# A change to a kernel

A Trainium2 kernel in raw Bass for eight cores. Each change is traced through the code before it is run; then its result is given, and at the end why.

## The inputs

From the reference program:

~~~python
kernel_name = 'mk_prb_d1_jaxref_1024_1404c6'
def setup_inputs(seed: int = 0):
    np.random.seed(seed)
    _w = jnp.asarray
    def _L0_attn_setup():
        import jax, jax.numpy as jnp
        import numpy as np
        D_MODEL = 1024
        N_HEADS = 16
        D_LATENT = 256
        HEAD_DIM = D_MODEL // N_HEADS
        def apply_rope(x):
            B, T, H, D = x.shape
            inv_freq = 1.0 / 10000.0 ** (jnp.arange(0, D, 2, dtype=jnp.float32) / D)
            t = jnp.arange(T, dtype=jnp.float32)
            freqs = t[:, None] * inv_freq[None, :]
            sin_f = jnp.sin(freqs)[None, :, None, :]
            cos_f = jnp.cos(freqs)[None, :, None, :]
            x1, x2 = jnp.split(x, 2, axis=-1)
            return jnp.concatenate([x1 * cos_f - x2 * sin_f, x1 * sin_f + x2 * cos_f], axis=-1)
        key = jax.random.key(seed)
        ks = jax.random.split(key, 10)
        B, T = (4, 4096)
        s = lambda fan_in: 1.0 / np.sqrt(fan_in)
        return {'x': jax.random.normal(ks[0], (B, T, D_MODEL), dtype=jnp.float32), 'Wq': jax.random.normal(ks[1], (D_MODEL, D_MODEL), dtype=jnp.float32) * s(D_MODEL), 'bq': jnp.zeros((D_MODEL,), jnp.float32), 'Wdown': jax.random.normal(ks[2], (D_MODEL, D_LATENT), dtype=jnp.float32) * s(D_MODEL), 'bdown': jnp.zeros((D_LATENT,), jnp.float32), 'Wup': jax.random.normal(ks[3], (D_LATENT, 2 * D_MODEL), dtype=jnp.float32) * s(D_LATENT), 'bup': jnp.zeros((2 * D_MODEL,), jnp.float32), 'Wout': jax.random.normal(ks[4], (D_MODEL, D_MODEL), dtype=jnp.float32) * s(D_MODEL), 'bout': jnp.zeros((D_MODEL,), jnp.float32)}
    _L0_attn_in = _L0_attn_setup()
    def _L0_ffn_setup():
        import jax, jax.numpy as jnp
        import numpy as np
        B, S, D, E = (2, 2048, 1024, 8)
        key = jax.random.key(seed)
        ks = jax.random.split(key, 5)
        x = jax.random.normal(ks[0], (B, S, D), dtype=jnp.float32)
        router_w = jax.random.normal(ks[1], (E, D), dtype=jnp.float32) * 0.02
        router_b = jnp.zeros((E,), dtype=jnp.float32)
        expert_w = jax.random.normal(ks[2], (E, D, D), dtype=jnp.float32) * 0.02
        expert_b = jnp.zeros((E, D), dtype=jnp.float32)
        return {'x': x, 'router_w': router_w, 'router_b': router_b, 'expert_w': expert_w, 'expert_b': expert_b}
    _L0_ffn_in = _L0_ffn_setup()
    _d = {
        "L0_attn_x": _L0_attn_in["x"],
        "L0_attn_Wq": _L0_attn_in["Wq"],
        "L0_attn_bq": _L0_attn_in["bq"],
        "L0_attn_Wdown": _L0_attn_in["Wdown"],
        "L0_attn_bdown": _L0_attn_in["bdown"],
        "L0_attn_Wup": _L0_attn_in["Wup"],
        "L0_attn_bup": _L0_attn_in["bup"],
        "L0_attn_Wout": _L0_attn_in["Wout"],
        "L0_attn_bout": _L0_attn_in["bout"],
        "L0_ffn_router_w": _L0_ffn_in["router_w"],
        "L0_ffn_router_b": _L0_ffn_in["router_b"],
        "L0_ffn_expert_w": _L0_ffn_in["expert_w"],
        "L0_ffn_expert_b": _L0_ffn_in["expert_b"],
    }
    _x0 = _d["L0_attn_x"]
    _d["L0_attn_x"] = jax.random.normal(jax.random.fold_in(jax.random.key(seed), 1), (8, 4096, 1024), dtype=_x0.dtype)
    del _x0
    return _d
~~~

## The kernel

This version passes the check below. Parts that the changes do not touch are left out, as marked.

~~~python
import numpy as np
import concourse.bass as bass
import concourse.mybir as mybir
from concourse.bass_utils import run_bass_kernel_spmd
F32 = mybir.dt.float32
BF16 = mybir.dt.bfloat16
I32 = mybir.dt.int32
AF = mybir.ActivationFunctionType
ALU = mybir.AluOpType
AX = mybir.AxisListType
NCORES = 8
T_ALL = 4096
TOK = 256
NT = T_ALL // TOK
NTILE = 39
EROWS = 4096
TABROWS = 8 * EROWS + 128
def build_core():
    nc = bass.Bass("TRN2", target_bir_lowering=False)
    def din(name, shape, dt=F32):
        return nc.dram_tensor(name, shape, dt, kind="ExternalInput").ap()
    x_d = din("x", [T_ALL, 1024])
    xT_d = din("xT", [NT, 128, 2048])
    wq_d = din("wq", [4, 128, 2048])
    wdn_d = din("wdn", [128, 2048])
    wk_d = din("wk", [128, 2048])
    wv_d = din("wv", [128, 2048])
    wo_d = din("wo", [2, 128, 4096])
    exw_d = din("exw", [16, 128, 4096])
    rwT_d = din("rwT", [128, 256])
    bq_d = din("bq", [128, 8])
    bk_d = din("bk", [128, 8])
    bv_d = din("bv", [128, 8])
    bdn_d = din("bdn", [128, 2])
    exb_d = din("exb", [8, 1024])
    bo_d = din("bo", [1, 1024])
    rb_d = din("rb", [128, 8])
    out_d = nc.dram_tensor("out", [T_ALL + 256, 1024], F32, kind="ExternalOutput").ap()
    xs_d = nc.dram_tensor("xs", [T_ALL + 1, 1024], BF16).ap()
    tab_d = nc.dram_tensor("tab", [TABROWS, 2], I32).ap()
    EXP0 = 16512
    cur = [EXP0 + 8 * 16384]
    def at(name, shape, dt, offset):
        return nc.alloc_sbuf_tensor_at(name, shape, dt, offset=offset)
    def new(name, shape, dt):
        n = 1
        for s in shape[1:]:
            n *= s
        n *= 2 if dt == BF16 else 4
        o = cur[0]
        cur[0] += (n + 31) // 32 * 32
        assert cur[0] <= 229368, cur[0]
        return at(name, shape, dt, o)
    def hi(c):
        return EXP0 + 8192 * c + 4096
    wx = [at("wx%d" % c, [128, 4096], BF16, EXP0 + 8192 * c) for c in range(16)]
    x0b = [at("x0b%d" % g, [128, 1024], F32, hi(g)) for g in range(2)]
    xT = [at("xT%d" % r, [128, 1024], F32, hi(2 + r)) for r in range(2)]
    wq = [at("wq%d" % b, [128, 2048], BF16, hi(4 + b)) for b in range(4)]
    wk = at("wk_sb", [128, 2048], BF16, hi(8))
    wv = at("wv_sb", [128, 2048], BF16, hi(9))
    wdn = at("wdn_sb", [128, 2048], BF16, hi(10))
    xnT = at("xnT", [128, 2048], BF16, hi(11))
    xn = at("xn", [128, 2048], BF16, hi(12))
    x1b = [at("x1b%d" % g, [128, 1024], F32, hi(13 + g)) for g in range(2)]
    M0 = hi(15)
# ... lines 67 to 76 left out
    tri8 = at("tri8", [128, 64], F32, M0 + 2976)
    wo = new("wo_sb", [128, 8192], BF16)
    x2b = [new("x2b%d" % g, [128, 1024], F32) for g in range(2)]
    x3b = [new("x3b%d" % g, [128, 1024], F32) for g in range(2)]
# ... lines 81 to 89 left out
    lat = new("lat", [128, 512], BF16)
    exb9 = new("exb9", [128, 1024], BF16)
    idbf = new("idbf", [128, 128], BF16)
    umat = new("umat", [128, 128], BF16)
# ... lines 94 to 133 left out
    par39 = new("par39", [128, NTILE], F32)
    idf = new("idf", [128, NTILE], F32)
    gate = new("gate", [128, NTILE], F32)
    idxg = new("idxg", [128, NTILE], I32)
    idxs = new("idxs", [128, NTILE], I32)
    fill = at("fill", [128, 512], I32, sf_off(nc, sf))
    OT0 = sf_off(nc, oT[0])
    irow = at("irow", [128, 128], F32, OT0)
    onesf = at("onesf", [128, 128], F32, OT0 + 512)
    c32 = at("c32", [128, 32], F32, OT0 + 1536)
    jm = at("jm", [128, 128], F32, OT0 + 1664)
    je = at("je", [128, 32], F32, OT0 + 2176)
    rsum = at("rsum", [128, 8], F32, OT0 + 2304)
    dif8 = at("dif8", [128, 64], F32, OT0 + 2560)
    pr8 = at("pr8", [128, 128], F32, OT0 + 2816)
    QS0 = sf_off(nc, qs)
    KS0 = sf_off(nc, ks)
    VS0 = sf_off(nc, vs)
    NG = 6
    xga = [at("xga%d" % b, [128, 1024], BF16, hi(11) + 2048 * b) for b in range(2)]
    xg = [at("xg%d" % b, [128, 1024], BF16, (QS0 if b < 3 else VS0) + 2048 * (b % 3))
          for b in range(NG)]
    xgT = [at("xgT%d" % b, [128, 1024], BF16, KS0 + 2048 * b) for b in range(2)]
    mrow = new("mrow", [64, 256], I32)
    midf = at("midf", [64, 128], F32, M0 + 1280)
    mgf = at("mgf", [64, 128], F32, M0 + 1792)
    X2O = sf_off(nc, x2b[0])
    yb = [at("y%d" % b, [128, 1024], F32, X2O + 4096 * b) for b in range(4)]
    meta_f = meta[:].bitcast(F32)
    mrow_f = mrow[:].bitcast(F32)
    from contextlib import ExitStack
    with ExitStack() as st:
        e = st.enter_context
        ps = e(nc.psum_tensor("ps", [128, 4096], F32))
        ps_bf = ps[:].bitcast(BF16)
        def sem(n):
            return e(nc.semaphore(n))
        g_const = sem("g_const")
        d_x = [sem("d_x%d" % b) for b in range(4)]
        d_o = [sem("d_o%d" % b) for b in range(4)]
        d_xt0 = sem("d_xt0")
        d_xt = sem("d_xt")
        d_xs = sem("d_xs")
        d_zero = sem("d_zero")
        d_xq = sem("d_xq")
        d_xk = sem("d_xk")
        d_xv = sem("d_xv")
        d_small = sem("d_small")
        d_rw = sem("d_rw")
        d_exb = sem("d_exb")
        d_wdn = sem("d_wdn")
        d_wq = [sem("d_wq%d" % b) for b in range(4)]
        d_wk = sem("d_wk")
        d_wv = sem("d_wv")
        d_wo = sem("d_wo")
        d_elo = sem("d_elo")
        d_ehi = sem("d_ehi")
        d_tab = sem("d_tab")
        d_scat = sem("d_scat")
        d_meta = sem("d_meta")
        d_ga = [sem("d_ga%d" % b) for b in range(2)]
        d_g = [sem("d_g%d" % b) for b in range(NG)]
        d_y = [sem("d_y%d" % b) for b in range(4)]
        p_rw = sem("p_rw")
        p_lat = sem("p_lat")
        p_gt = sem("p_gt")
        p_q = sem("p_q")
        p_av = sem("p_av")
        p_k = sem("p_k")
        p_v = sem("p_v")
        p_xt = sem("p_xt")
        p_rp = sem("p_rp")
        p_s = sem("p_s")
        p_vt = sem("p_vt")
        p_lg = sem("p_lg")
        p_rk = sem("p_rk")
        p_op = sem("p_op")
        p_meta = sem("p_meta")
        p_gx = sem("p_gx")
        p_y = sem("p_y")
        a_lat = sem("a_lat")
        a_rstd = sem("a_rstd")
        a_ava = sem("a_ava")
        a_avb = sem("a_avb")
        a_apply = sem("a_apply")
        a_v = sem("a_v")
        a_rp = sem("a_rp")
        a_exp = sem("a_exp")
        a_vst = sem("a_vst")
        a_gexp = sem("a_gexp")
# ... lines 224 to 240 left out
        v_idx = sem("v_idx")
        v_y = sem("v_y")
        block = e(nc.Block())
        def re(a, pat, **kw):
            return a.rearrange(pat, **kw)
        def bank(b, n=512):
            return ps[:, 512 * b:512 * b + n]
        LG0 = 7 * 512 + 256
# ... lines 249 to 251 left out
        def blocks(t):
            return re(t[:], "p (s c t) -> p s c t", s=7, c=8)
        @block.gpsimd
        def _(gpsimd):
            def iota(out, pat, base=0, cm=0):
                return gpsimd.iota(out, pat, base=base, channel_multiplier=cm,
                                   allow_small_or_imprecise_dtypes=True)
            def wload(dst, src, s):
                gpsimd.dma_start(out=dst, in_=src).then_inc(s, 16)
# ... lines 261 to 275 left out
            gpsimd.drain()
            gpsimd.iota(fl[:, :, 0], [[0, 2], [1, 128]], base=T_ALL,
                        channel_multiplier=0)
            gpsimd.drain().then_inc(g_const, 1)
# ... lines 280 to 285 left out
            for r in range(2):
                wload(wo[:, 4096 * r:4096 * r + 4096], wo_d[r], d_wo)
            gpsimd.wait_ge(v_const, 1)
            wload(exb9[0:8, :], exb_d, d_exb)
            wload(exb9[8:9, :], bo_d, d_exb)
            def elo(c):
                wload(wx[c][:, 0:2048], exw_d[c][:, 0:2048], d_elo)
            def ehi(c):
                wload(wx[c][:, 2048:4096], exw_d[c][:, 2048:4096], d_ehi)
            def scatter(i):
                gpsimd.wait_ge(v_slot, i + 1)
                for g in range(2):
                    c = 2 * i + g
                    gpsimd.indirect_dma_start(
                        out=tab_d[:, :],
                        out_offset=bass.IndirectOffsetOnAxis(ap=sloti[:, c:c + 1], axis=0),
                        in_=meta[:, 2 * c:2 * c + 2], in_offset=None).then_inc(d_scat, 16)
            def gather(j):
                dst = xga[j] if j < 2 else xg[(j - 2) % NG]
                s = d_ga[j] if j < 2 else d_g[(j - 2) % NG]
                gpsimd.indirect_dma_start(
                    out=dst[:], out_offset=None, in_=xs_d[:, :],
                    in_offset=bass.IndirectOffsetOnAxis(ap=idxg[:, j:j + 1], axis=0),
                ).then_inc(s, 16)
            gpsimd.wait_ge(d_tab, 32)
            for i in range(NT):
                scatter(i)
                if i >= 1:
                    gpsimd.wait_ge(d_xv, 32 * (i + 1))
                if 1 <= i <= 13:
                    elo(i - 1)
                if 11 <= i <= 13:
                    elo(i + 2)
                if i == NT - 2:
                    gpsimd.wait_ge(d_o[0], 32 * 4)
                    ehi(0)
                    ehi(1)
                    gpsimd.wait_ge(p_rp, NT)
                    ehi(2)
                    ehi(3)
                    gpsimd.wait_ge(d_xs, 16 * NT)
                    ehi(12)
            gpsimd.wait_ge(d_scat, 32 * NT)
            gpsimd.wait_ge(v_tab, 1)
            gpsimd.indirect_dma_start(
                out=mrow[0:NTILE, :], out_offset=None,
                in_=re(tab_d, "(t p) two -> t (p two)", p=128),
                in_offset=bass.IndirectOffsetOnAxis(ap=rowi[0:NTILE, 0:1], axis=0),
            ).then_inc(d_meta, 16)
            gpsimd.wait_ge(p_lat, NT)
            ehi(10)
            gpsimd.wait_ge(d_o[1], 32 * 4)
            ehi(13)
            ehi(14)
            gpsimd.wait_ge(d_zero, 16)
            gpsimd.wait_ge(v_idx, 1)
            gpsimd.wait_ge(p_q, 4 * NT)
            gather(0)
            gather(1)
            ehi(4)
            ehi(5)
            gpsimd.wait_ge(p_s, 2 * NT)
            for j in range(2, 5):
                gather(j)
            gpsimd.wait_ge(p_v, 2 * NT)
            for c in range(6, 10):
                ehi(c)
            gpsimd.wait_ge(p_vt, 2 * NT)
            for j in range(5, 8):
                gather(j)
            gpsimd.wait_ge(p_meta, 1)
            ehi(15)
            gpsimd.wait_ge(p_gx, 2)
            ehi(11)
            for j in range(NTILE):
                if j >= 2 and j + NG < NTILE:
                    gpsimd.wait_ge(p_gx, j + 1)
                    gather(j + NG)
                gpsimd.wait_ge(v_y, j + 1)
                if j == 0:
                    for b in range(2, 4):
                        gpsimd.wait_ge(d_o[b], 32 * 4)
                if j >= 2:
                    gpsimd.wait_ge(d_y[(j - 2) % 4], 16 * ((j - 2) // 4 + 1))
                gpsimd.indirect_dma_start(
                    out=out_d[:, :],
                    out_offset=bass.IndirectOffsetOnAxis(ap=idxs[:, j:j + 1], axis=0),
                    in_=yb[j % 4][:], in_offset=None,
                    compute_op=ALU.add).then_inc(d_y[j % 4], 16)
            for b in range(4):
                gpsimd.wait_ge(d_y[b], 16 * ((NTILE - 1 - b) // 4 + 1))
        @block.vector
        def _(vector):
            tt = vector.tensor_tensor
            vector.memset(onesb[:], 1.0)
            vector.memset(onesf[:], 1.0 / 1024.0)
            vector.memset(epsc[:], 1e-5)
            vector.memset(tabi[:], 0)
            vector.memset(exb9[:], 0.0)
            vector.memset(ghT[:], 0.0)
            for b in range(3):
                vector.memset(ghx[b][:], 0.0)
            vector.drain()
            for b in range(3):
                vector.memset(re(ghx[b][:], "p (g c) -> p g c", g=2)[:, :, 8:9], 1.0)
            vector.drain().then_inc(v_const, 1)
            vector.wait_ge(g_const, 1)
            vector.tensor_scalar(out=idbf[:], in0=irow[:], scalar1=icol[:, 0:1],
                                 scalar2=None, op0=ALU.is_equal)
            vector.tensor_scalar(out=utri[:], in0=irow[:], scalar1=icol[:, 0:1],
                                 scalar2=None, op0=ALU.is_gt)
            vector.tensor_scalar(out=c32[:], in0=c32[:], scalar1=icol[:, 0:1],
                                 scalar2=None, op0=ALU.is_equal)
            vector.tensor_scalar(out=umat[:], in0=jm[:], scalar1=icol[:, 0:1],
                                 scalar2=None, op0=ALU.is_equal)
            vector.tensor_scalar(out=emat[:], in0=je[:], scalar1=icol[:, 0:1],
                                 scalar2=-1.0e9, op0=ALU.is_equal, op1=ALU.mult)
            vector.tensor_scalar(out=tri8[:], in0=dif8[:], scalar1=0.0,
                                 scalar2=None, op0=ALU.is_ge)
            vector.tensor_copy(out=par39[:], in_=pr8[:, 0:NTILE])
            vector.tensor_scalar(out=id32[:], in0=irow[0:64, 0:64], scalar1=icol[0:64, 0:1],
                                 scalar2=None, op0=ALU.is_equal)
            vector.drain()
            vector.tensor_reduce(out=sel[:], in_=re(c32[:], "p (c e) -> p e c", c=4),
                                 axis=AX.X, op=ALU.add)
            vector.drain().then_inc(v_const, 1)
            def stats_half(i, g):
                if g == 0:
                    vector.wait_ge(d_x[i % 4], 32 * (i // 4 + 1))
                for s in range(2):
                    vector.bn_stats(out=stats[:, 12 * g + 6 * s:12 * g + 6 * s + 6],
                                    in_=xb[i % 4][g][:, 512 * s:512 * s + 512])
            def stats_aggr():
                vector.drain()
                for g in range(2):
                    vector.bn_aggr(out=mv[:, 2 * g:2 * g + 2],
                                   in_=stats[:, 12 * g:12 * g + 12])
                vector.drain().then_inc(v_stats, 1)
            def neg_mean(i):
                vector.wait_ge(a_rstd, i + 1)
                vector.scalar_tensor_tensor(
                    out=negb[:], in0=re(mv[:], "p (g two) -> p g two", two=2)[:, :, 0],
                    scalar=-1.0, in1=rinv[:], op0=ALU.mult,
                    op1=ALU.mult).then_inc(v_negb, 1)
            def xnt_evac(i):
                for g in range(2):
                    vector.wait_ge(p_xt, 2 * i + g + 1)
                    vector.tensor_copy(
                        out=re(xnT[:], "p (k t) -> p k t", k=8)[:, :, 128 * g:128 * g + 128],
                        in_=re(ps_bf[:, 1024 * g:1024 * (1 + g)],
                               "p (k t) -> p k t", k=8)).then_inc(v_xt, 1)
            def routing1(i):
                l3 = re(lg[:], "p (g e) -> p g e", g=2)
                v3 = re(val[:], "p (g e) -> p g e", g=2)
                vector.wait_ge(p_lg, i + 1)
                tt(out=l3, in0=re(ps[:, LG0:LG0 + 16], "p (g e) -> p g e", g=2),
                   in1=rinv[:].unsqueeze(2).broadcast_to([128, 2, 8]), op=ALU.mult)
                vector.drain()
                tt(out=l3, in0=l3, in1=rbt[:].unsqueeze(1).broadcast_to([128, 2, 8]),
                   op=ALU.add)
                vector.drain()
                vector.tensor_reduce(out=mxl[:], in_=l3, axis=AX.X, op=ALU.max)
                vector.drain()
                tt(out=l3, in0=l3, in1=mxl[:].unsqueeze(2).broadcast_to([128, 2, 8]),
                   op=ALU.subtract)
                vector.drain().then_inc(v_lg, 1)
                vector.scalar_tensor_tensor(out=val[:], in0=lg[:], scalar=0.0, in1=w8[:],
                                            op0=ALU.is_ge, op1=ALU.mult)
                vector.drain()
                vector.tensor_reduce(out=vm[:], in_=v3, axis=AX.X, op=ALU.max)
                vector.drain()
                tt(out=re(oh[:], "p (g e) -> p g e", g=2), in0=v3,
                   in1=vm[:].unsqueeze(2).broadcast_to([128, 2, 8]), op=ALU.is_equal)
                vector.drain().then_inc(v_oh, 1)
            def routing2(i):
                t3 = re(t1[:], "p (g e) -> p g e", g=2)
                o3 = re(oh[:], "p (g e) -> p g e", g=2)
                gate = re(meta_f, "p (c two) -> p c two", two=2)[:, 2 * i:2 * i + 2, 1]
                vector.wait_ge(p_rk, i + 1)
                tt(out=t3, in0=re(ps[:, RK0:RK0 + 16], "p (g e) -> p g e", g=2),
                   in1=base[:].unsqueeze(1).broadcast_to([128, 2, 8]), op=ALU.add)
                vector.wait_ge(a_gexp, i + 1)
                vector.tensor_reduce(out=den[:], in_=re(gex[:], "p (g e) -> p g e", g=2),
                                     axis=AX.X, op=ALU.add)
                vector.drain()
                tt(out=t3, in0=t3, in1=o3, op=ALU.mult)
                vector.reciprocal(out=gate, in_=den[:])
                tt(out=base[:], in0=base[:], in1=ps[:, TOT0:TOT0 + 8], op=ALU.add)
                vector.drain()
                vector.tensor_reduce(out=slotf[:], in_=t3, axis=AX.X, op=ALU.add)
                if i >= 3:
                    vector.wait_ge(p_gt, i - 2)
                tt(out=re(ghx[i % 3][:], "p (g c) -> p g c", g=2)[:, :, 0:8], in0=o3,
                   in1=gate.unsqueeze(2).broadcast_to([128, 2, 8]), op=ALU.mult)
                vector.drain()
                vector.tensor_copy(out=sloti[:, 2 * i:2 * i + 2], in_=slotf[:])
                vector.drain().then_inc(v_slot, 1)
            def proj_evac(b, dst, bias):
                d4 = re(blocks(dst)[:, 0:7:2, 2 * b:2 * b + 2, :], "p s c t -> p c s t")
                return tt(out=d4,
                          in0=re(bank(b), "p (c s t) -> p c s t", c=2, s=4),
                          in1=bias[:, 2 * b:2 * b + 2].unsqueeze(2).unsqueeze(3)
                          .broadcast_to([128, 2, 4, 64]), op=ALU.add)
            def sm1(i, h):
                s3 = re(bank(h), "p (o c) -> p o c", c=32)
                vector.wait_ge(p_s, 2 * i + h + 1)
                vector.tensor_reduce(out=mx16[h][:], in_=s3, axis=AX.X, op=ALU.max)
                vector.drain()
                if i == 0 and h == 0:
                    vector.wait_ge(d_tab, 32)
                if 2 * i + h >= 1:
                    vector.wait_ge(a_exp, 2 * i + h)
                tt(out=re(sf[:], "p (o c) -> p o c", c=32), in0=s3,
                   in1=mx16[h][:].unsqueeze(2).broadcast_to([128, 16, 32]),
                   op=ALU.subtract).then_inc(v_sub, 1)
            def sm2(i, h):
                p3 = re(pe[h][:], "p (o c) -> p o c", c=32)
                vector.wait_ge(a_exp, 2 * i + h + 1)
                vector.tensor_reduce(out=s16[:], in_=p3, axis=AX.X, op=ALU.add)
                vector.drain()
                vector.reciprocal(out=r16[:], in_=s16[:])
                vector.drain()
                tt(out=p3, in0=p3, in1=r16[:].unsqueeze(2).broadcast_to([128, 16, 32]),
                   op=ALU.mult)
                vector.drain()
                if i > 0:
                    vector.wait_ge(p_av, 2 * (i - 1) + h + 1)
                vector.transpose(out=pT[h][:], in_=pe[h][:]).then_inc(v_pt, 1)
            OPB = [[3, 2], [6, 4]]
            def op_evac(i, h, n):
                xs_ = xb[i % 4][h][:, 512 * n:512 * n + 512]
                ob = OPB[h][n] if i < NT - 1 else 2 * h + n
                vector.wait_ge(p_op, 4 * i + 2 * h + n + 1)
                tt(out=xs_, in0=bank(ob), in1=xs_, op=ALU.add).then_inc(v_op, 1)
            def tile_table():
                tm = re(tmpt[:, 0:256], "p (e m) -> p e m", e=8)
                vector.tensor_scalar(out=n8[:], in0=w8[:, 0:8], scalar1=-8.0,
                                     scalar2=float(EROWS), op0=ALU.add, op1=ALU.mult)
                vector.drain()
                tt(out=n8[:], in0=base[:], in1=n8[:], op=ALU.add)
                vector.drain()
                tt(out=tm, in0=n8[:].unsqueeze(2).broadcast_to([128, 8, 32]),
                   in1=i128[:].unsqueeze(1).broadcast_to([128, 8, 32]), op=ALU.is_gt)
                vector.drain()
                vector.tensor_reduce(out=tl8[:], in_=tm, axis=AX.X, op=ALU.add)
                vector.drain()
                vector.tensor_scalar(out=tl8[:], in0=tl8[:], scalar1=1.0, scalar2=None,
                                     op0=ALU.max)
                vector.drain()
                t8 = re(tmpt[:, 0:64], "p (e f) -> p e f", e=8)
                tt(out=t8, in0=tl8[:].unsqueeze(1).broadcast_to([128, 8, 8]),
                   in1=re(tri8[:], "p (e f) -> p e f", e=8), op=ALU.mult)
                vector.drain()
                vector.tensor_reduce(out=ce8[:], in_=t8, axis=AX.X, op=ALU.add)
                vector.drain()
                vector.tensor_scalar(out=gec[:], in0=ce8[:], scalar1=icol[:, 0:1],
                                     scalar2=None, op0=ALU.is_le)
                tj = re(tmpt[0:1, 0:8 * NTILE], "p (j e) -> p j e", e=8)
                tt(out=tj, in0=iota39[0:1, :].unsqueeze(2).broadcast_to([1, NTILE, 8]),
                   in1=ce8[0:1, :].unsqueeze(1).broadcast_to([1, NTILE, 8]), op=ALU.is_ge)
                vector.drain()
                vector.tensor_reduce(out=ejc[:], in_=gec[:], axis=AX.X, op=ALU.add)
                vector.tensor_reduce(out=ej[0:1, :], in_=tj, axis=AX.X, op=ALU.add)
                vector.drain()
                tt(out=gec[:], in0=gec[:], in1=tl8[:], op=ALU.mult)
                vector.tensor_scalar(out=tabi[0:1, 0:NTILE], in0=ej[0:1, :], scalar1=7.0,
                                     scalar2=512.0, op0=ALU.min, op1=ALU.mult)
                vector.drain()
                vector.tensor_reduce(out=csc[:], in_=gec[:], axis=AX.X, op=ALU.add)
                vector.drain()
                tt(out=csc[:], in0=icol[:], in1=csc[:], op=ALU.subtract)
                vector.drain()
                vector.scalar_tensor_tensor(out=csc[:], in0=ejc[:], scalar=32.0,
                                            in1=csc[:], op0=ALU.mult, op1=ALU.add)
                vector.drain()
                vector.tensor_scalar(out=rowi[:], in0=csc[:], scalar1=256.0, scalar2=None,
                                     op0=ALU.min)
                vector.drain().then_inc(v_tab, 1)
            def meta_rows():
                vector.wait_ge(d_meta, 16)
                mr = re(mrow[0:NTILE, :], "p (t two) -> p t two", two=2)
                mf = re(mrow_f[0:NTILE, :], "p (t two) -> p t two", two=2)
                vector.tensor_copy(out=midf[0:NTILE, :], in_=mr[:, :, 0])
                vector.tensor_copy(out=mgf[0:NTILE, :], in_=mf[:, :, 1])
                vector.drain().then_inc(v_meta, 1)
            def meta_cols():
                vector.wait_ge(p_meta, 1)
                vector.tensor_copy(out=idf[:], in_=ps[:, 3584:3584 + NTILE])
                vector.tensor_copy(out=gate[:], in_=ps[:, 3648:3648 + NTILE])
                vector.drain()
                vector.tensor_scalar(out=idxg[:], in0=idf[:], scalar1=float(T_ALL),
                                     scalar2=None, op0=ALU.min)
                vector.scalar_tensor_tensor(out=cs[:], in0=idf[:], scalar=float(T_ALL),
                                            in1=par39[:], op0=ALU.is_ge, op1=ALU.mult)
                vector.drain()
                tt(out=idxs[:], in0=idf[:], in1=cs[:], op=ALU.add)
                vector.drain().then_inc(v_idx, 1)
            def y_evac(j):
                vector.wait_ge(p_y, j + 1)
                if j == 0:
                    vector.wait_ge(d_o[2], 32 * 4)
                if j == 2:
                    vector.wait_ge(d_o[3], 32 * 4)
                if j >= 4:
                    vector.wait_ge(d_y[j % 4], 16 * (j // 4))
                vector.tensor_scalar(out=yb[j % 4][:], in0=bank(2 * (j % 3), 1024),
                                     scalar1=gate[:, j:j + 1], scalar2=None,
                                     op0=ALU.mult).then_inc(v_y, 1)
            stats_half(0, 0)
            stats_half(0, 1)
            stats_aggr()
            r3 = re(rT[:], "p (k e) -> p k e", k=8)[:, :, 0:8]
            vector.wait_ge(d_rw, 16)
            vector.tensor_reduce(out=rsum[:], in_=re(r3, "p k e -> p e k"),
                                 axis=AX.X, op=ALU.add).then_inc(v_rw, 1)
            neg_mean(0)
            vector.wait_ge(p_rw, 1)
            tt(out=r3, in0=r3, in1=ps[:, 1536:1544].unsqueeze(1).broadcast_to([128, 8, 8]),
               op=ALU.subtract).then_inc(v_rw, 1)
            xnt_evac(0)
            vector.wait_ge(d_small, 16 * 5)
            routing1(0)
            for i in range(NT + 1):
                if i > 0:
                    vector.wait_ge(p_gt, i)
                    vector.tensor_copy(out=ghT[0:32, :],
                                       in_=ps_bf[0:32, GT0:GT0 + 256]).then_inc(v_ght, 1)
                if i < NT:
                    for b in range(4):
                        vector.wait_ge(p_q, 4 * i + b + 1)
                        proj_evac(b, qs, bq).then_inc(v_q, 1)
                        if b == 0:
                            routing2(i)
                    if i == 0:
                        stats_half(1, 0)
# ... lines 621 to 627 left out
                    if i + 1 < NT:
                        xnt_evac(i + 1)
                    else:
                        tile_table()
                    if i + 2 < NT:
# ... lines 633 to 636 left out
                        op_evac(i - 1, 0, 0)
                    if i + 1 < NT:
                        routing1(i + 1)
                    if i > 0:
                        op_evac(i - 1, 0, 1)
                    sm1(i, 0)
                    sm1(i, 1)
                    if i + 2 < NT:
                        neg_mean(i + 2)
                    if i == NT - 1:
                        meta_rows()
                    if i > 0:
                        op_evac(i - 1, 1, 0)
                    if i == NT - 1:
                        meta_cols()
                    if i > 0:
                        op_evac(i - 1, 1, 1)
                    sm2(i, 0)
                    sm2(i, 1)
                else:
                    y_evac(0)
                    y_evac(1)
                    for h in range(2):
                        for n in range(2):
                            op_evac(i - 1, h, n)
            for j in range(2, NTILE):
                y_evac(j)
        @block.scalar
        def _(scalar):
            def rstd(i):
                scalar.wait_ge(v_stats, i + 1)
                scalar.activation(out=lnv[:],
                                  in_=re(mv[:], "p (g two) -> p g two", two=2)[:, :, 1],
                                  func=AF.Ln, bias=epsc[:, 0:1])
                scalar.drain()
                if i > 0:
                    scalar.wait_ge(v_oh, i)
                scalar.activation(out=rinv[:], in_=lnv[:], func=AF.Exp,
                                  scale=-0.5).then_inc(a_rstd, 1)
            def apply(i):
                scalar.wait_ge(v_negb, i + 1)
                if i > 0:
                    scalar.wait_ge(p_xt, 2 * i)
                    scalar.wait_ge(d_xs, 16 * i)
                for g in range(2):
                    scalar.activation(out=xn[:, 1024 * g:1024 * g + 1024],
                                      in_=xb[i % 4][g][:],
                                      func=AF.Identity, scale=rinv[:, g:g + 1],
                                      bias=negb[:, g:g + 1]).then_inc(a_apply, 1)
            def rp_evac(i):
                scalar.wait_ge(p_rp, i + 1)
                if i > 0:
                    scalar.wait_ge(p_lg, i)
                scalar.copy(out=rp[:], in_=bank(2, 256)).then_inc(a_rp, 1)
            def gate_exp(i):
                scalar.wait_ge(v_lg, i + 1)
                if i > 0:
                    scalar.wait_ge(v_slot, i)
                scalar.activation(out=gex[:], in_=lg[:], func=AF.Exp).then_inc(a_gexp, 1)
            def gx_evac(j):
                scalar.wait_ge(p_gx, j + 1)
                if j >= 2:
                    scalar.wait_ge(p_y, j - 1)
                b = 6 + j % 2
                scalar.copy(out=xgT[j % 2][:], in_=ps_bf[:, 1024 * b:1024 * b + 1024]
                            ).then_inc(a_gx, 1)
            def av_evac(i, h, s):
                scalar.wait_ge(p_av, 2 * i + h + 1)
                if i > 0:
                    scalar.wait_ge(p_op, 4 * (i - 1) + 2 * h + 2)
                for hl in range(2):
                    ins = scalar.copy(
                        out=re(oT[h][64 * hl:64 * hl + 64, :], "p (c j t) -> p c j t",
                               c=8, j=2),
                        in_=re(ps[64 * hl:64 * hl + 64, 2048:4096],
                               "p (t j l c) -> p l c j t", j=2, l=2, c=8)[:, hl])
                ins.then_inc(s, 1)
# ... lines 714 to 733 left out
            for i in range(NT + 1):
                if i < NT:
# ... lines 736 to 745 left out
                    if i + 1 < NT:
                        apply(i + 1)
                else:
                    gx_evac(0)
                    gx_evac(1)
                if i > 0:
                    av_evac(i - 1, 0, a_ava)
                if i < NT:
                    for r in range(2):
                        scalar.wait_ge(p_v, 2 * i + r + 1)
                        if i > 0 and r == 0:
                            scalar.wait_ge(p_vt, 2 * i)
                        for c in range(4 * r, 4 * r + 4):
# ... lines 759 to 790 left out
        def _(tensor):
            mm = tensor.matmul
            def xnt(i):
                for g in range(2):
                    tensor.wait_ge(a_apply, 2 * i + g + 1)
                    for k in range(8):
                        o = 1024 * g + 128 * k
                        ins = tensor.transpose(
                            out=ps_bf[:, o:o + 128],
                            in_=xn[:, 1024 * g + 128 * k:1024 * g + 128 * k + 128],
                            identity=idbf[:])
                    ins.then_inc(p_xt, 1)
# ... lines 803 to 815 left out
            def logits(i):
                tensor.wait_ge(a_rp, i + 1)
                for g in range(2):
                    ins = mm(out=ps[:, LG0 + 8 * g:LG0 + 8 * g + 8],
                             lhsT=rp[:, 128 * g:128 * g + 128], rhs=sel[:],
                             start=True, stop=True)
                ins.then_inc(p_lg, 1)
            def ranks(i):
                tensor.wait_ge(v_oh, i + 1)
                mm(out=ps[:, RK0:RK0 + 8], lhsT=utri[:], rhs=oh[:, 0:8],
                   start=True, stop=True)
                mm(out=ps[:, RK0 + 8:RK0 + 16], lhsT=utri[:], rhs=oh[:, 8:16],
                   start=True, stop=False)
                mm(out=ps[:, RK0 + 8:RK0 + 16], lhsT=onesb[:], rhs=oh[:, 0:8],
                   start=False, stop=True)
                mm(out=ps[:, TOT0:TOT0 + 8], lhsT=onesb[:], rhs=oh[:, 0:8],
                   start=True, stop=False)
                mm(out=ps[:, TOT0:TOT0 + 8], lhsT=onesb[:], rhs=oh[:, 8:16],
                   start=False, stop=True).then_inc(p_rk, 1)
            def av(i, h):
                for o in range(16):
                    for a in range(4):
                        c0 = 512 * (4 + a) + 32 * o
                        ins = mm(out=ps[:, c0:c0 + 32],
                                 lhsT=vst[h][32 * a:32 * a + 32, 128 * o:128 * o + 128],
                                 rhs=pT[h][32 * a:32 * a + 32, 32 * o:32 * o + 32],
                                 start=True, stop=True, tile_position=(32 * a, 0))
                ins.then_inc(p_av, 1)
            def pair(t, h, tk):
                c0 = 1536 * h + tk
                return t[64 * h:64 * h + 64, c0:c0 + 31 * 64 + 1:64]
            OPB = [[3, 2], [6, 4]]
            def outproj(i, h, n, lo, hi_):
                ob = bank(OPB[h][n] if i < NT - 1 else 2 * h + n)
                for k in range(lo, hi_):
                    if k == 0:
                        mm(out=ob, lhsT=ghT[:, 128 * h:128 * h + 128],
                           rhs=exb9[:, 512 * n:512 * n + 512], start=True, stop=False)
                    else:
                        w0 = 1024 * (k - 1) + 512 * n
                        ins = mm(out=ob, lhsT=oT[h][:, 128 * k - 128:128 * k],
                                 rhs=wo[:, w0:w0 + 512], start=False, stop=(k == 8))
                if hi_ == 9:
                    ins.then_inc(p_op, 1)
            def scores(i, h, part):
                for o in range(8 * part, 8 * part + 8):
                    for a in range(4):
                        tk = 16 * a + o
                        ins = mm(out=ps[32 * a:32 * a + 32, 512 * h + 32 * o:512 * h + 32 * o + 32],
                                 lhsT=pair(qs, h, tk), rhs=pair(ks, h, tk),
                                 start=False, stop=(o == 15), skip_group_check=True,
                                 tile_position=(64 * h, 32 * a))
                if part == 1:
                    ins.then_inc(p_s, 1)
            def vtrans(i, h, part):
                for o in range(8 * part, 8 * part + 8):
                    for a in range(4):
                        tk = 16 * a + o
                        ins = tensor.transpose(
                            out=ps_bf[32 * a:32 * a + 32,
                                      1024 * (2 + h) + 64 * o:1024 * (2 + h) + 64 * o + 64],
                            in_=pair(vs, h, tk),
                            identity=idbf[64 * h:64 * h + 64, 64 * h:64 * h + 64],
                            tile_position=(64 * h, 32 * a))
                if part == 1:
                    ins.then_inc(p_vt, 1)
            def gx(j):
                if j < 2:
                    tensor.wait_ge(d_ga[j], 16)
                else:
                    tensor.wait_ge(d_g[(j - 2) % NG], 16 * ((j - 2) // NG + 1))
                    tensor.wait_ge(a_gx, j - 1)
                src = xga[j] if j < 2 else xg[(j - 2) % NG]
                for k in range(8):
                    o = 1024 * (6 + j % 2) + 128 * k
                    ins = tensor.transpose(out=ps_bf[:, o:o + 128],
                                           in_=src[:, 128 * k:128 * k + 128],
                                           identity=idbf[:])
                ins.then_inc(p_gx, 1)
            wreg = [tensor.alloc_register("woff%d" % q) for q in range(4)]
            def expert_tile(j):
# ... lines 897 to 920 left out
            for i in range(NT):
# ... lines 922 to 1029 left out
                if i > 0:
                    tensor.wait_ge(a_avb, i)
                else:
                    tensor.wait_ge(a_v, 2)
                if i + 1 < NT:
# ... lines 1035 to 1060 left out
            L = NT - 1
# ... lines 1062 to 1082 left out
            av(L, 1)
            tensor.wait_ge(v_y, 1)
            outproj(L, 0, 0, 0, 9)
            outproj(L, 0, 1, 0, 9)
            tensor.wait_ge(a_avb, NT)
            tensor.wait_ge(v_y, 2)
            outproj(L, 1, 0, 0, 9)
            gx(2)
            outproj(L, 1, 1, 0, 9)
            for j in range(2, NTILE):
# ... lines 1093 to 1097 left out
                    tensor.wait_ge(v_op, 4 * NT)
                if j >= 5:
                    tensor.wait_ge(v_y, j - 2)
                expert_tile(j)
        @block.sync
        def _(sync):
            def dma(dst, src, s, slow=False):
                sync.dma_start(out=dst, in_=src,
                               allow_slow_non_contiguous=slow).then_inc(s, 16)
            def xload(i):
                for g in range(2):
                    r0 = TOK * i + 128 * g
                    dma(xb[i % 4][g][:], x_d[r0:r0 + 128, :], d_x[i % 4])
            def xtload(i):
                sync.wait_ge(p_rp, i)
                for r in range(2):
                    dma(xT[r][:], xT_d[i][:, 1024 * r:1024 * r + 1024], d_xt)
            def xsstore(i):
                sync.wait_ge(a_apply, 2 * (i + 1))
                dma(re(xs_d[TOK * i:TOK * (i + 1), :], "(g p) n -> p g n", p=128),
                    re(xn[:], "p (g n) -> p g n", g=2), d_xs)
            def swap(t, s):
                v = re(t[:], "p (s n) -> p s n", s=7)
                dma(v[0:64, 1:4:2], v[64:128, 0:3:2], s)
                dma(v[64:128, 3:6:2], v[0:64, 4:7:2], s)
            def ostore(i, h):
                sync.wait_ge(v_op, 4 * i + 2 * h + 2)
                dma(out_d[TOK * i + 128 * h:TOK * i + 128 * h + 128, :],
                    xb[i % 4][h][:], d_o[i % 4])
            xload(0)
            sync.wait_ge(v_const, 1)
            dma(xs_d[T_ALL:T_ALL + 1, :], exb9[64:65, :], d_zero)
            sync.wait_ge(g_const, 1)
            dma(re(tab_d[0:8 * EROWS, :], "(q j) two -> q (j two)", q=128), fill[:], d_tab)
            dma(re(tab_d[8 * EROWS:TABROWS, :], "(q j) two -> q (j two)", q=1),
                fill[0:1, 0:256], d_tab)
            sync.wait_ge(d_wq[0], 16)
            xload(1)
            xsstore(0)
            sync.wait_ge(d_wq[2], 16)
            xtload(1)
            sync.wait_ge(d_wv, 16)
            xload(2)
            for i in range(NT):
                sync.wait_ge(v_q, 4 * (i + 1))
                swap(qs, d_xq)
                sync.wait_ge(v_k, 4 * (i + 1))
                swap(ks, d_xk)
                sync.wait_ge(a_v, 2 * (i + 1))
                swap(vs, d_xv)
                if i + 2 < NT:
                    xtload(i + 2)
                if i + 1 < NT:
                    xsstore(i + 1)
                if i >= 1:
                    ostore(i - 1, 0)
                    ostore(i - 1, 1)
                if i + 3 < NT:
                    if i >= 1:
                        sync.wait_ge(d_o[(i - 1) % 4], 32 * ((i - 1) // 4 + 1))
                    xload(i + 3)
            ostore(NT - 1, 0)
            ostore(NT - 1, 1)
            for b in range(4):
                sync.wait_ge(d_o[b], 32 * 4)
    return nc
def release(engine, values):
    for v in values:
        engine.free_register(engine.get_value_cache().lower(v))
def sf_off(nc, t):
    return t.manual_sbuf_range[0]
def kernel(L0_attn_x, L0_attn_Wq, L0_attn_bq, L0_attn_Wdown, L0_attn_bdown,
# ... lines 1170 to 1174 left out
    bup = np.asarray(L0_attn_bup).reshape(16, 2, 64)
    def rows(w):
        k = w.shape[0] // 128
        return c_(w.reshape(k, 128, -1).transpose(1, 0, 2).reshape(128, -1))
    wq = np.asarray(L0_attn_Wq)
    wo = np.asarray(L0_attn_Wout)
    shared = {
        "wq": c_(np.stack([rows(wq[:, 256 * b:256 * b + 256]) for b in range(4)])),
        "wdn": rows(np.asarray(L0_attn_Wdown)),
        "wk": rows(wup[:, :, 0, :].reshape(256, 1024)),
        "wv": rows(wup[:, :, 1, :].reshape(256, 1024)),
        "wo": c_(np.stack([rows(wo[0:512]), rows(wo[512:1024])])),
        "exw": c_(np.asarray(L0_ffn_expert_w).reshape(8, 2, 512, 8, 128)
                  .transpose(1, 3, 4, 0, 2).reshape(16, 128, 4096)),
# ... lines 1189 to 1199 left out
    for c in range(NCORES):
        m = dict(shared)
        xc = np.asarray(L0_attn_x)[c]
        m["x"] = c_(xc)
        m["xT"] = c_(xc.reshape(NT, TOK, 8, 128).transpose(0, 3, 2, 1).reshape(NT, 128, 2048))
        in_maps.append(m)
    res = run_bass_kernel_spmd(nc, in_maps, core_ids=list(range(NCORES)))
    return np.stack([res.results[c]["out"][:T_ALL] for c in range(NCORES)], axis=0)
~~~

## The check

Each version is built for the chip and then run in the instruction-level simulator with its race detector on. The run must end, and the outputs must be finite and agree with the reference within bounds. A version can fail by a data race, a semaphore race, a deadlock, NaN or inf, wrong values, a read of memory that it has not written, or a refusal by the build. The simulator fills memory that was never written with NaN and refuses most reads of bytes that still belong to an earlier tile.

## Change 1, to the kernel above

~~~diff
--- before.py
+++ after.py
@@ -158,6 +158,8 @@
     midf = at("midf", [64, 128], F32, M0 + 1280)
     mgf = at("mgf", [64, 128], F32, M0 + 1792)
     X2O = sf_off(nc, x2b[0])
+    WO0 = sf_off(nc, wo)
+    xa = [at("xa%d" % b, [128, 1024], F32, WO0 + 4096 * b) for b in range(4)]
     yb = [at("y%d" % b, [128, 1024], F32, X2O + 4096 * b) for b in range(4)]
     meta_f = meta[:].bitcast(F32)
     mrow_f = mrow[:].bitcast(F32)
@@ -193,6 +195,7 @@
         d_meta = sem("d_meta")
         d_ga = [sem("d_ga%d" % b) for b in range(2)]
         d_g = [sem("d_g%d" % b) for b in range(NG)]
+        d_xa = [sem("d_xa%d" % b) for b in range(4)]
         d_y = [sem("d_y%d" % b) for b in range(4)]
         p_rw = sem("p_rw")
         p_lat = sem("p_lat")
@@ -357,21 +360,40 @@
             ehi(15)
             gpsimd.wait_ge(p_gx, 2)
             ehi(11)
-            for j in range(NTILE):
-                if j >= 2 and j + NG < NTILE:
-                    gpsimd.wait_ge(p_gx, j + 1)
-                    gather(j + NG)
+            def rows(j):
+                gpsimd.indirect_dma_start(
+                    out=xa[(j - 2) % 4][:], out_offset=None, in_=out_d[:, :],
+                    in_offset=bass.IndirectOffsetOnAxis(ap=idxs[:, j:j + 1], axis=0),
+                ).then_inc(d_xa[(j - 2) % 4], 16)
+            def scatter_add(j):
                 gpsimd.wait_ge(v_y, j + 1)
-                if j == 0:
-                    for b in range(2, 4):
-                        gpsimd.wait_ge(d_o[b], 32 * 4)
-                if j >= 2:
-                    gpsimd.wait_ge(d_y[(j - 2) % 4], 16 * ((j - 2) // 4 + 1))
                 gpsimd.indirect_dma_start(
                     out=out_d[:, :],
                     out_offset=bass.IndirectOffsetOnAxis(ap=idxs[:, j:j + 1], axis=0),
                     in_=yb[j % 4][:], in_offset=None,
                     compute_op=ALU.add).then_inc(d_y[j % 4], 16)
+            for j in range(NTILE):
+                if j >= 2 and j + NG < NTILE:
+                    gpsimd.wait_ge(p_gx, j + 1)
+                    gather(j + NG)
+                if j == 1:
+                    gpsimd.wait_ge(p_op, 4 * NT)
+                    for b in range(4):
+                        gpsimd.wait_ge(d_o[b], 32 * 4)
+                    for q in range(2, 6):
+                        rows(q)
+                if j == 2:
+                    scatter_add(0)
+                    scatter_add(1)
+                if j >= 2:
+                    gpsimd.wait_ge(v_y, j + 1)
+                    gpsimd.wait_ge(d_y[(j - 2) % 4], 16 * ((j - 2) // 4 + 1))
+                    gpsimd.indirect_dma_start(
+                        out=out_d[:, :],
+                        out_offset=bass.IndirectOffsetOnAxis(ap=idxs[:, j:j + 1], axis=0),
+                        in_=yb[j % 4][:], in_offset=None).then_inc(d_y[j % 4], 16)
+                    if j + 4 < NTILE:
+                        rows(j + 4)
             for b in range(4):
                 gpsimd.wait_ge(d_y[b], 16 * ((NTILE - 1 - b) // 4 + 1))
         @block.vector
@@ -588,9 +610,16 @@
                     vector.wait_ge(d_o[3], 32 * 4)
                 if j >= 4:
                     vector.wait_ge(d_y[j % 4], 16 * (j // 4))
-                vector.tensor_scalar(out=yb[j % 4][:], in0=bank(2 * (j % 3), 1024),
-                                     scalar1=gate[:, j:j + 1], scalar2=None,
-                                     op0=ALU.mult).then_inc(v_y, 1)
+                if j < 2:
+                    vector.tensor_scalar(out=yb[j % 4][:], in0=bank(2 * (j % 3), 1024),
+                                         scalar1=gate[:, j:j + 1], scalar2=None,
+                                         op0=ALU.mult).then_inc(v_y, 1)
+                else:
+                    vector.wait_ge(d_xa[(j - 2) % 4], 16 * ((j - 2) // 4 + 1))
+                    vector.scalar_tensor_tensor(
+                        out=yb[j % 4][:], in0=bank(2 * (j % 3), 1024),
+                        scalar=gate[:, j:j + 1], in1=xa[(j - 2) % 4][:],
+                        op0=ALU.mult, op1=ALU.add).then_inc(v_y, 1)
             stats_half(0, 0)
             stats_half(0, 1)
             stats_aggr()
~~~

### Trace

1. The diff, in order.
 - `WO0`, `xa`: four [128,1024] F32 tiles over `wo`.
 - `d_xa`: four new semaphores.
 - gpsimd: `rows(j)` gathers rows of `out_d` by `idxs` column j into `xa[(j-2)%4]`. `scatter_add` keeps the accumulating scatter for tiles 0 and 1. Tiles 2 to 38 become plain scatters. The waits on `d_o[2..3]` at j=0 become waits on `p_op` and all of `d_o` at j=1.
 - vector: for j >= 2, `y_evac` waits on `d_xa` and computes PSUM times gate plus `xa`.

2. Space and legality. `wo` is 8192 BF16, 16384 bytes per partition; `xa` is 4 x 4096 = 16384. The overlay is exact. `scalar_tensor_tensor` takes one tensor from PSUM, one from SBUF, and a [128,1] F32 scalar; the Trainium skill's PSUM page permits one PSUM tensor input on VectorE. The gather is a plain F32 copy issued from GpSimd. Legal.

3. Does a gather overwrite `wo` while a projection still reads it? `outproj` increments `p_op` on its last matmul, four per i, so 64 covers all of it. `gpsimd.wait_ge(p_op, 4 * NT)` stands before `rows(2)`. TensorE matmuls finish in program order by the skill, so the last increment covers the earlier reads. The load of `wo` precedes those matmuls. No printed line reads `wo` later; `expert_tile` is left out in part and nothing is assumed from it.

4. Do the gathers see the stored residual rows? `ostore` increments `d_o[i % 4]` twice per i, 4 values of i each, so 32*4 = 128 is the full total. All four are awaited at j=1 before `rows(2)`. A full total cannot be filled early by another DMA. The scatter-adds of tiles 0 and 1 come after this too, so the removed j=0 waits are subsumed.

5. Can the new wait deadlock? At j=0 gpsimd now issues nothing. At j=1 it needs `p_op` = 64 and the stores. PE's last projections need `v_y` 1 and 2, which `y_evac(0)` and `y_evac(1)` give. Their waits reach `d_o[2]`, whose last store is of i=14, done earlier. `gx(2)` lies between projections and needs `d_g[0]` = 16; `gather(2)` was issued before the loop. Vector then runs four `op_evac` of i=15, sync stores it, `d_o[3]` completes. `y_evac(2)` waits `d_o[3]` and `d_xa[0]` = 16, from `rows(2)`. No cycle is visible.

6. Counts on `d_xa`. Tile q uses slot (q-2)%4, threshold 16*((q-2)//4+1): q=2 slot 0, 16; q=6 slot 0, 32; q=38 slot 0, 160 = ten gathers (2,6,...,38). Slot 0's second gather is issued at j=2 after `v_y` >= 3, so `y_evac(2)` has consumed slot 0 and its first gather is finished. One gather per semaphore is in flight. The reuse of `xa` is closed by the same `v_y` wait.

7. Counts on `d_y` and reuse of `yb`. At j=2 `scatter_add(0)` and `(1)` are issued, then `d_y[0]` >= 16 is awaited, then scatter 2. `y_evac(4)` waits `d_y[0]` >= 16. At j=20, scatter 20 waits `d_y[2]` >= 80 for scatter 18 (2,6,10,14,18: five). The last, j=38, waits `d_y[0]` >= 160 for scatter 36. The end totals are 10, 10, 10 and 9 scatters. These agree.

8. Which rows of `out_d` do the indirect DMAs touch? Real ids are below 4096; `oh` is one-hot, so each token has one slot and sits in one tile. Read-then-plain-write of a real row is therefore private to its tile, and tiles 0 and 1 share no real row with later tiles. Values for `[:T_ALL]` come out as before.

9. The padding rows. `fill` has ids `base=T_ALL` with pattern `[[0, 2], [1, 128]]`: lane l carries 4096+l. `idxs` adds `par39` where the id is at least 4096, and `out_d` has 256 spare rows, which fits two sets of 128. `par39` itself is copied from `pr8`, which a left-out iota line writes; the name and the two-deep scatter discipline indicate alternation by tile. So two tiles of equal parity with padding in the same lane name the same spare row. The old loop ordered exactly this: scatter j waited for scatter j-2, whose parity is equal, while j-1 used the other set.

10. Are the new reads ordered the same way? `rows(j + 4)` is issued right after scatter j, with no wait on `d_y[j % 4]` between. Tiles j and j+4 have equal parity. Scatter j may be writing spare row 4096+128p+l while gather j+4 reads it. The DMA page of the Trainium skill states that two DMAs, even through one queue, are unordered without a completion semaphore wait.

11. Does any other line order them? Scatter j's increment is awaited only at iteration j+2. In the other direction, scatter j+2 waits `v_y` >= j+3, which implies `d_xa` of tile j+2, not of tile j+4. So gather j+4 is also unordered against scatter j+2's write, again of equal parity.

12. Does the data reach it? `tile_table` rounds each expert up to 128 rows; 4096 tokens give 32 tiles plus up to seven. Unused tail tiles get `rowi` 256 by `min` with 256, the all-fill block. With 37 or fewer used tiles, tile 38 is all padding and tile 36 holds padding, as a partial end or as fill. `rows(38)` is issued at iteration 34; scatter 36 follows at iteration 36 without a wait for it. They meet on the same rows of equal parity. Expert ends four tiles apart would meet earlier under step 10.

13. A second question: are the spare rows written before being read? No printed store writes rows 4096 and up before `rows(q)`. If the output starts as NaN, the gathers would read NaN from the first padded tile. The old accumulating DMA also read those rows as its destination, so how the simulator initialises the output is not decided here.

14. Forecast. SBUF reuse, semaphore counts, progress and real rows hold. The fault found is the unordered read of spare `out_d` rows against in-flight plain scatters of equal parity, very likely reached by the padded tail. NaN from unwritten spare rows is a lesser possibility. A data race is expected, with some chance of passing if the detector does not resolve indirect rows.

Verdict before the run: it fails with a data race (chance of passing: 33 in 100).

### Result

The version failed with a data race.

~~~text
RaceCondition: Single-core race (core 0)
READ(out) without proper synchronization with prior op WRITE(out) that updates d_y0 to 32, but this READ only waited on d_y0 >= 16. Both are SDMA packets (numbered per (queue, engine) ring, over the whole run, in the order their producers registered them): prior is packet #97 on SWDGE queue 0 (qPoolDynamic) engine 9; current is packet #98 on SWDGE queue 0 (qPoolDynamic) engine 9: same ring (engine 9), but no packet from #97 up to (not including) #98 carries DMB, and a bit on the later packet itself orders nothing before it. Remedy: DMB on the earlier packet (or one between them) if the produce [cut]
Prior Instruction I-420 :  PL DMACopy out=[dt.float32@out_set:[[1024, 4352], [1, 1024]]] in=[dt.float32@y0_180_set:[[1024, 128], [1, 1024]], dt.int32@idxs_153_set+4:[[39, 128], [1, 1]], R[Pool_last_index]] queue=qPoolDynamic mode=Copy oob_is_err=True cce_op=AluOpType.bypass single_packet=False ant_dge_precooked=False  update:S[d_y0]+=16
Current Instruction I-422 :  PL DMACopy out=[dt.float32@xa2_178_set:[[1024, 128], [1, 1024]]] in=[dt.float32@out_set:[[1024, 4352], [1, 1024]], dt.int32@idxs_153_set+8:[[39, 128], [1, 1]], R[Pool_last_index]] queue=qPoolDynamic mode=Copy oob_is_err=True cce_op=AluOpType.bypass single_packet=False ant_dge_precooked=False  update:S[d_xa2]+=16
~~~

## Trying a fix

Step 10 found it: I-420 is scatter 4 (`idxs` +4, `d_y0` to 32), I-422 is `rows(8)` (`xa2`), covered only to 16; the remedy text is cut. A repair needs the awaited scatter before `rows`, and step 11's reverse edge, including tiles 0 and 1.

~~~diff
--- before.py
+++ after.py
@@ -384,4 +384,6 @@
                         rows(q)
                 if j == 2:
+                    for b in range(4):
+                        gpsimd.wait_ge(d_xa[b], 16)
                     scatter_add(0)
                     scatter_add(1)
@@ -389,10 +391,13 @@
                     gpsimd.wait_ge(v_y, j + 1)
                     gpsimd.wait_ge(d_y[(j - 2) % 4], 16 * ((j - 2) // 4 + 1))
+                    if j + 2 < NTILE:
+                        gpsimd.wait_ge(d_xa[j % 4], 16 * (j // 4 + 1))
                     gpsimd.indirect_dma_start(
                         out=out_d[:, :],
                         out_offset=bass.IndirectOffsetOnAxis(ap=idxs[:, j:j + 1], axis=0),
                         in_=yb[j % 4][:], in_offset=None).then_inc(d_y[j % 4], 16)
-                    if j + 4 < NTILE:
-                        rows(j + 4)
+                    if j >= 3 and j + 3 < NTILE:
+                        gpsimd.wait_ge(d_y[(j - 1) % 4], 16 * ((j - 1) // 4 + 1))
+                        rows(j + 3)
             for b in range(4):
                 gpsimd.wait_ge(d_y[b], 16 * ((NTILE - 1 - b) // 4 + 1))
~~~

Gather q is now issued at iteration q-3, after scatter q-4 is complete, and is complete before scatter q-2. Every equal-parity pair is ordered in both directions. Tiles 6 to 38 are each gathered once, and slot counts stay 16 apart. No tile is added, and the waits name DMAs already issued, so progress should hold. The remaining risks are NaN from unwritten spare rows and the left-out source of `par39`. Chance of passing: 80 in 100.

The patched version passed the check.

The run confirms that the added waits remove the race and that no NaN fails the check; no hunk was tested alone, and the patched version was not run on a chip. The patch cures the fault and issues gathers 6 to 38 one iteration later. The message reports only the read after the write. Within one ring a later packet's write comes after an earlier packet's read, so step 11's reverse edge needs its `d_xa` waits only where the gather's and the scatter's packets for a row run on different engines, which the run does not show. "Gather q is now issued at iteration q-3" is false for tiles 2, 3 and 5, which are still issued at j=1.

## Why change 1 failed

The DMA page of the Trainium skill gives the rule: a DMA that reads bytes which an earlier DMA writes needs a wait on the earlier one's completion semaphore, and one queue does not supply it. The original kernel never gathered from `out_d`, and each scatter waited for the one two before.

On a chip the unordered read is real, but the code confines its bytes to the padding lane and back to a spare row, outside `[:T_ALL]`. Only the checker objects, provided `par39`, whose source is left out, only offsets spare rows (not run).

The trace in hindsight. Steps 10 and 11 decided it, the second with "awaited only at iteration j+2". The counts of steps 6 and 7 recompute correctly.

One claim is false: step 12's "tile 36 holds padding" for 37 used tiles, since a last tile with all 128 rows real has none. The earlier meeting it allowed is the likely one here.

Step 9's parity rests on the left-out source of `par39`. Step 13's NaN did not fail the check: the patched version still gathers the spare rows of `out_d` and passed. How the simulator initialises them is not shown.

To carry over. When an accumulating scatter becomes gather, add and plain scatter on one DRAM tensor, check each prefetch gather against every scatter, earlier or later, that can be in flight with it and can name the same rows, padding rows included, and find the completion wait between them.
